# A change to a kernel

A Trainium2 kernel in raw Bass. Each change is traced through the code before it is run; then its result is given, and at the end why.

## The inputs

From the reference program:

~~~python
kernel_name = 'mk_flamingo_gated_d2_seqx_r8_4b876e'
~~~

The reference program's inputs, by name, type and shape:

~~~text
x: float32 [16, 128, 128]
ctx_1024: float32 [16, 77, 128]
g_xattn: float32 [2]
g_ffn: float32 [2]
L0_xattn_W: float32 [128, 128]
L0_xattn_b: float32 [128]
L0_ffn_input_ids: int32 [2, 64]
L0_ffn_gate_w: float32 [16, 128]
L0_ffn_gate_b: float32 [16]
L0_ffn_w13: float32 [16, 128, 128]
L0_ffn_w2: float32 [16, 128, 64]
L0_ffn_w13_s: float32 [128, 128]
L0_ffn_w2_s: float32 [128, 64]
L1_xattn_Wq: float32 [128, 128]
L1_xattn_bq: float32 [128]
L1_xattn_Wk: float32 [128, 128]
L1_xattn_bk: float32 [128]
L1_xattn_Wv: float32 [128, 128]
L1_xattn_bv: float32 [128]
L1_xattn_Wo: float32 [128, 128]
L1_xattn_bo: float32 [128]
L1_ffn_router_w: float32 [8, 128]
L1_ffn_up_proj: float32 [8, 128, 256]
L1_ffn_down_proj: float32 [8, 128, 128]
~~~

## The kernel

This version passes the check below. Parts that the changes do not touch are left out, as marked.

~~~python
from contextlib import ExitStack
import concourse.bass as bass
from concourse import mybir
F32 = mybir.dt.float32
F32R = mybir.dt.float32r
ALU = mybir.AluOpType
ACT = mybir.ActivationFunctionType
AX = mybir.AxisListType.X
P = 128
NB = 16
S = 77
GB = 4
NG = NB // GB
GT = GB * P
# ... lines 15 to 27 left out
START = 1
# ... lines 29 to 50 left out
class Moe:
    def __init__(self, name, phase, experts, topk, units, shared, scale, x_base, lo_base, route_base):
        self.name, self.phase, self.E, self.K = name, phase, experts, topk
        self.units, self.shared, self.scale = units, shared, scale
        self.W = experts + 8 - topk
        self.x_base, self.lo_base, self.route_base = x_base, lo_base, route_base
def flamingo(nc, x, ctx, g_xattn, g_ffn, w0, b0, gate_w, gate_b, w13, w2, w13_s, w2_s,
             wq, bq, wk, bk, wv, bv, wo, bo, router_w, up, down, ident, vs_seed, out, comb_rows):
    with ExitStack() as stack:
        at = [16512]
        def sb(name, shape, dt=F32, offset=None):
            size = 4
            for n in shape[1:]:
                size *= n
            if offset is None:
                offset = at[0]
                at[0] += -(-size // 32) * 32
            place[name] = offset
            return nc.alloc_sbuf_tensor_at(name, shape, dt, offset=offset)
        place = {}
        def psum(name, shape=(P, 512)):
            return stack.enter_context(nc.psum_tensor(name, list(shape), F32))
        def sem(name):
            return stack.enter_context(nc.semaphore(name))
# ... lines 75 to 77 left out
        xf = sb("xf", [P, GT], F32, place["xl"])
        KS = sb("KS", [P, NB * HK], F32R)
        wraw = sb("wraw", [P, 4, P], F32, place["KS"])
        w13raw = sb("w13raw", [P, 17 * P], F32, place["KS"] + 16 * P)
        w2raw = sb("w2raw", [P, NB * 64 + 128], F32, place["KS"] + 16 * P + 4 * 17 * P)
# ... lines 83 to 85 left out
        UPH = sb("UPH", [P, 8 * 2 * P], F32R, place["WBH"])
        UPL = sb("UPL", [P, 8 * 2 * P], F32R, place["WBL"])
        W2T = sb("W2T", [P, 9, P])
        sg = sb("sg", [P, 2, GT])
        hb = sb("hb", [P, 2, GT])
        hs = sb("hs", [64, GT])
        PX = sb("PX", [P, 2, HK], F32, place["sg"])
        kr = sb("kr", [P, NHG, NB * S])
        QS = sb("QS", [P, NHG * GT], F32R, place["kr"])
        VX = sb("VX", [P, 2 * NC * P + 320], F32, place["kr"] + 4 * NHG * GT)
        CN = sb("CN", [P, NB, P])
        upraw = sb("upraw", [P, 8 * 2 * P], F32, place["CN"])
        cT = sb("cT", [P, NB * S])
        downw = sb("downw", [P, 8, P], F32, place["cT"])
        MT = sb("MT", [P, NB * S + 48])
        pt = sb("pt", [P, NC * P], F32, place["MT"])
        Vn = sb("Vn", [P, NB, P])
        bctx = sb("bctx", [1, NB * S])
        ct = sb("ct", [P, P], F32, place["bctx"])
        CR = sb("CR", [P, RING, GT], F32, place["CN"])
        RK = sb("RK", [P, NHG, 6, 32], F32R)
        RQ = sb("RQ", [P, NHG, 5, 32], F32R, None)
        I = sb("I", [P, P])
        xn = sb("xn", [P, GT])
        WX = sb("WX", [P, 3, P])
        WQH = sb("WQH", [P, P], F32R)
        WQL = sb("WQL", [P, P], F32R)
        W0 = sb("W0", [P, P])
        graw = sb("graw", [24, P])
        GW = sb("GW", [P, 48], F32R)
        kf = sb("kf", [P, GS], F32, place["sg"])
        kh = sb("kh", [P, GS], F32R, place["sg"] + 1 * 1280)
        kl = sb("kl", [P, GS], F32R, place["sg"] + 2 * 1280)
        PA = sb("PA", [P, GS], F32, place["sg"] + 3 * 1280)
        ptA = sb("ptA", [S, GT], F32, place["sg"] + 4 * 1280)
        qf = sb("qf", [P, GT], F32, place["W2T"])
        qh = sb("qh", [P, GT], F32R, place["W2T"] + 4 * GT)
        qf0 = sb("qf0", [P, GT], F32, place["MT"])
        qh0 = sb("qh0", [P, GT], F32R, place["MT"] + 4 * GT)
# ... lines 125 to 130 stand in the diff
        mask4 = sb("mask4", [P, HG])
        ones = sb("ones", [1, P])
        cols = sb("cols", [P, 4])
        tg = sb("tg", [P, 4])
        mhalf = sb("mhalf", [P, GB])
        st = sb("st", [P, GB, 6])
        mv = sb("mv", [P, GB, 2])
        ve = sb("ve", [P, GB])
        rstd = sb("rstd", [P, GB])
        amax = sb("amax", [P, GB])
        asum = sb("asum", [P, 3, GB])
        cmx = sb("cmx", [P, NHG, HG])
        ql = sb("ql", [P, GT], F32R, place["bctx"] + 4 * GT)
        lgt = sb("lgt", [P, GB, 16])
# ... lines 145 to 156 left out
        bank = [psum(f"bank{i}") for i in range(5)]
        Ybank = psum("Ybank", (P, 2 * 512))
        Tb = psum("Tb")
        bC = [Ybank[:, 0:GT], Ybank[:, GT:2 * GT], bank[4], Tb]
        bOut = [bank[3], Ybank[:, GT:2 * GT]]
        bR0 = [Ybank[:, 0:GT], Tb[:]]
        bVn = [Ybank[:, 0:GT], Ybank[:, GT:2 * GT], bank[3], bank[4]]
        Gb, Ub, Eb = bank[0:2], bank[2:4], bank[4]
        in_id, in_ctx, in_x0, in_x, in_small, in_w, in_w0, in_b0, in_gw, in_col = map(sem, (
            "in_id", "in_ctx", "in_x0", "in_x", "in_small", "in_w", "in_w0", "in_b0", "in_gw", "in_col"))
        gw_hi = sem("gw_hi")
        in_w13, in_w2, in_up, in_seed, in_vs = map(sem, ("in_w13", "in_w2", "in_up", "in_seed", "in_vs"))
        built = sem("built")
        d_set = sem("d_set")
        tg_rdy = sem("tg_rdy")
        su_mm, su_a, su_d = map(sem, ("su_mm", "su_a", "su_d"))
        stats, aggr, var_rdy, rstd_rdy, xn_rdy, xnT, xh_rdy, xl_rdy, x_done = map(sem, (
            "stats", "aggr", "var_rdy", "rstd_rdy", "xn_rdy", "xnT", "xh_rdy", "xl_rdy", "x_done"))
        a_sc, a_max, a_exp, a_ptr, a_ptc, a_sum, a_rec, a_r, a_pv = map(sem, (
            "a_sc", "a_max", "a_exp", "a_ptr", "a_ptc", "a_sum", "a_rec", "a_r", "a_pv"))
        v_mm, v_done, k_mm, k_f, k_h, k_l, rk_mm, kr_done, ks_done = map(sem, (
            "v_mm", "v_done", "k_mm", "k_f", "k_h", "k_l", "rk_mm", "kr_done", "ks_done"))
        route = {n: sem("route_" + n) for n in (
            "mm", "add", "act", "tanh", "pair", "z", "score", "vals", "top", "keep", "rep", "msk", "w", "sum", "rec",
            "comb", "tr", "rdy")}
        rows_out = sem("rows_out")
        ring_in = [sem(f"ring_in{r}") for r in range(RING)]
        q_mm, q_f, q_h, q_l, qs_mm, qs_done, bo_add = map(sem, (
            "q_mm", "q_f", "q_h", "q_l", "qs_mm", "qs_done", "bo_add"))
# ... lines 186 to 192 stand in the diff
        mD = Moe("D", 3, 8, 2, 8, 0, 1.0, 8, 8, 4)
        for m in (mB, mD):
            m.g_done, m.u_done = sem(m.name + "_gate"), sem(m.name + "_up")
            m.dn, m.y_cp, m.y_tr = sem(m.name + "_down"), sem(m.name + "_y_copied"), sem(m.name + "_y_turned")
            m.s_done, m.t2 = sem(m.name + "_silu"), sem(m.name + "_gated")
            m.h_done = sem(m.name + "_hidden")
        mB.wh, mB.wl, mB.wd, mB.vals, mB.rep, mB.keep = WBH, WBL, W2T, valsB, repB, keepB
        mD.wh, mD.wl, mD.wd, mD.vals, mD.rep, mD.keep = UPH, UPL, downw, valsD, repD, keepD
        mB.gcol, mB.ucol = (lambda k: k * P), (lambda k: (8 + k) * P)
        mD.gcol, mD.ucol = (lambda k: 2 * k * P), (lambda k: (2 * k + 1) * P)
        mB.gw, mD.gw = 0, 32
        mB.per, mD.per = 2, 1
        mB.ring_in0, mD.ring_in0 = 0, 16 * mB.per * NG * mB.units // RING
        mB.tg, mD.tg = 2, 3
        passed = {e: sem(f"passed_{n}") for e, n in (
            (nc.vector, "dve"), (nc.tensor, "pe"), (nc.gpsimd, "pool"))}
        def wait_apart(eng, semaphore, value):
            eng.wait_ge(semaphore, value)
            eng.sem_inc(passed[eng], 1)
        def slot(g):
            return (g % 2) * GT
        def used(g, k):
            return not (isinstance(g, int) and g == 0 and k < 2)
        pieces = value_pieces()
        block = stack.enter_context(nc.Block())
        @block.sync
        def _(sp):
# ... lines 220 to 244 left out
            for h, c, row, key, n in pieces:
                col = c * VW + (h % UH - chunk_head(c)) * HD
                sp.dma_start(VS[row:row + n, :, col:col + HD],
                             Vn[key:key + n, :, h * HD:(h + 1) * HD]).then_inc(in_vs, 16)
            def weight_rows(m, g):
                sp.wait_ge(route["rdy"], m.route_base + g + 1)
                at = comb_rows[m.route_base + g]
                for t in range(GB):
                    sp.dma_start(at[0:m.E, t * P:(t + 1) * P], ct[32 * t:32 * t + m.E, :]).then_inc(rows_out, 16)
                sp.wait_ge(rows_out, 16 * GB * (m.route_base + g + 1))
                for k in range(m.units):
                    if m.units * g + k >= RING:
                        sp.wait_ge(m.h_done, START + m.units * g + k - RING + 1)
# ... lines 258 to 268 left out
            sp.wait_ge(mB.h_done, START + NG * mB.units)
# ... lines 270 to 273 left out
            for g in range(NG):
                weight_rows(mD, g)
            for g in range(NG):
                sp.wait_ge(x_done, START + mD.x_base + g + 1)
# ... lines 278 to 281 left out
        def _(pool):
# ... lines 283 to 299 left out
            def spread_keys(g, split_terms):
                for s in split_terms:
                    keys = kr[:, s, bass.ds(g * GS, GS)].rearrange("p (b k) -> p b k", b=GB)
                    dst = KS[:, bass.ds(g * (GB * HK), GB * HK)].rearrange(
# ... lines 304 to 332 left out
            def split_up(n):
                part = bass.ds(n * 512, 512)
                nc.gpsimd.tensor_copy(UPH[:, part], upraw[:, part]).then_inc(up_split, 1)
                wait_apart(pool, up_split, 2 * n + 1)
                nc.gpsimd.tensor_tensor(UPL[:, part], upraw[:, part], UPH[:, part].bitcast(F32),
                                        ALU.subtract).then_inc(up_split, 1)
            def add_bo(g):
                wait_apart(pool, xn_rdy, 2 * NG + g + 1)
                xg = X[:, bass.ds(g * GT, GT)].rearrange("p (b d) -> p b d", b=GB)
                nc.gpsimd.tensor_tensor(xg, xg, tgbo[:].unsqueeze(1).to_broadcast([P, GB, P]),
                                        ALU.add).then_inc(bo_add, 1)
            def norm_apply(n, g):
                wait_apart(pool, xnT, n - 1)
                rows = [xn[:].rearrange("p (b d) -> p b d", b=GB),
                        X[:, bass.ds(g * GT, GT)].rearrange("p (b d) -> p b d", b=GB)]
                nc.gpsimd.tensor_tensor(rows[0], rows[1], mv[:, :, 0:1].to_broadcast([P, GB, P]),
                                        ALU.subtract).then_inc(centred, 1)
                wait_apart(pool, centred, n - 2 * NG - 1)
                nc.gpsimd.tensor_tensor(rows[0], rows[0], rstd[:].unsqueeze(2).to_broadcast([P, GB, P]),
                                        ALU.mult).then_inc(xn_rdy, 1)
            def place_values(n, par, first=False):
                if not first:
                    wait_apart(pool, c_pv, START + n - 1)
                src = VS[:, bass.ds(n, 1), :].rearrange("p a (u j d) -> p (a u) j d", u=NU, j=CU)
# ... lines 357 to 367 left out
            def c_body(g, last):
                for t in range(GB):
# ... lines 370 to 375 left out
                    if t == GB - 1 and not last:
                        inv_std(2 * NG + 3 + g)
                        norm_apply(2 * NG + 3 + g, (g + 2) % NG)
            pool.wait_ge(in_seed, 32)
            pool.wait_ge(in_vs, 16 * len(pieces))
            place_values(0, 0, first=True)
            inv_std(2 * NG + 2)
            norm_apply(2 * NG + 2, 1)
            pool.wait_ge(mB.dn, START + NG * mB.units)
# ... lines 385 to 391 left out
        def _(pe):
            mm, tr = nc.tensor.matmul, nc.tensor.transpose
            for s in (rk_mm, a_ptr, a_pv, mB.dn, mD.dn, mB.y_tr, mD.y_tr, c_tr, c_pv, c_wo):
# ... lines 395 to 409 left out
            for g in range(NG):
                pe.wait_ge(su_a, g + 1)
                mm(bank[g][:, 0:GS], W0[:], cT[:, g * GS:(g + 1) * GS], start=True, stop=True).then_inc(su_mm, 1)
            pe.wait_ge(in_b0, 16)
            for g in range(NG):
# ... lines 415 to 419 left out
                mm(bC[g][0:1, 0:GS], cols[:, 0:1], cT[:, g * GS:(g + 1) * GS],
# ... lines 421 to 444 left out
            for g in range(NG):
# ... lines 446 to 448 left out
                for t in range(GB):
                    b = g * GB + t
                    i = mm(bVn[g][0:S, t * P:(t + 1) * P], cT[:, b * S:(b + 1) * S], WX[:, 1, :], start=True, stop=True)
                i.then_inc(v_mm, 1)
            bT, bK, bO, bV = bank[1], bank[2], bank[4], (bank[0], bank[3])
            def a_scores(g):
                pe.wait_ge(xh_rdy, g + 1)
                mm(Ybank[:, bass.ds(slot(g), GS)], ones[0:1, :], bctx[0:1, bass.ds(g * GS, GS)], start=True, stop=False,
                   skip_group_check=True)
                for t in range(GB):
                    i = mm(Ybank[:, bass.ds(slot(g) + t * S, S)], xf[:, t * P:(t + 1) * P],
                           MT[:, bass.ds(g * GS + t * S, S)], start=False, stop=t == GB - 1, skip_group_check=True)
                i.then_inc(a_sc, 1)
            def a_keys(g):
                mm(bK[:, 0:GS], WX[:, 0, :], cT[:, bass.ds(g * GS, GS)], start=True, stop=True).then_inc(k_mm, 1)
            def a_repeat(g, terms):
                if terms[0] == 0:
                    pe.wait_ge(k_l, g + 1)
                for s in terms:
                    pe.wait_ge(kr_done, START + NHG * g + max(0, s - 1))
                    mm(bV[s % 2][:, 0:GS], RK[:, s, 2:6, :].rearrange("p a b -> p (a b)"), kh[:], start=True, stop=False)
                    mm(bV[s % 2][:, 0:GS], RK[:, s, 0:4, :].rearrange("p a b -> p (a b)"), kl[:],
# ... lines 471 to 477 left out
            def a_mix(g):
                pe.wait_ge(a_ptc, START + g + 1)
                pe.wait_ge(x_done, START + g)
                for t in range(GB):
                    i = mm(bO[:, t * P:(t + 1) * P], ptA[:, t * P:(t + 1) * P],
                           CN[0:S, bass.ds(g * GB + t, 1), :].rearrange("p a d -> p (a d)"), start=True, stop=True)
# ... lines 484 to 499 left out
                a_keys(g + 1)
                a_repeat(g, (2, 3))
            def split3(dst, w, col, xs, inc):
                for n, (wp, xp) in enumerate(((w[0], xh), (w[0], xl), (w[1], xh))):
                    i = mm(dst, wp[:, col:col + P], xp[:, bass.ds(xs, GT)], start=n == 0, stop=n == 2)
                i.then_inc(inc, 1)
            def m_gate(m, g, k):
                split3(Gb[k % 2][:], (m.wh, m.wl), m.gcol(k), slot(g), m.g_done)
            def m_linear(m, g, k):
                split3(Ub[k % 2][:], (m.wh, m.wl), m.ucol(k), slot(g), m.u_done)
            def m_up(m, g, k, ring=True):
                if ring:
                    pe.wait_ge(m.t2, m.units * g + k - 1)
                if k == 0:
                    pe.wait_ge(xl_rdy, m.lo_base + g + 1)
# ... lines 515 to 532 stand in the diff
                for t in range(GB):
                    i = tr(to[:, t * P:(t + 1) * P], ysb[:, t * P:(t + 1) * P], I[:])
                i.then_inc(m.y_tr, 1)
            def m_logits(m, g):
                pe.wait_ge(xl_rdy, m.lo_base + g + 1)
                for t in range(GB):
                    at, own = slot(g) + t * P, 2 * m.E * t
                    mm(Tb[:, own:own + 2 * m.E], xh[:, at:at + P], GW[:, m.gw:m.gw + 2 * m.E], start=True, stop=False)
                    i = mm(Tb[:, own:own + m.E], xl[:, at:at + P], GW[:, m.gw:m.gw + m.E], start=False, stop=True)
                i.then_inc(route["mm"], 1)
            def m_route_T(m, g):
                pe.wait_ge(route["comb"], m.route_base + g + 1)
                tr(Tb[:, 0:P], comb[:].rearrange("p t e -> p (t e)"), I[:]).then_inc(route["tr"], 1)
            def m_body(m, g, nxt, then=None):
                more = nxt is not None and nxt[1] is m
                route_next = nxt is not None and nxt[1] is not None
                for k in range(m.units):
                    if k + 2 < m.units:
                        m_up(m, g, k + 2)
                    elif more:
                        m_up(m, g + 1, k + 2 - m.units)
                    if k == 0 and m.shared:
# ... lines 555 to 568 stand in the diff
                        then(k)
            a_probs_T(0)
            a_keys(0)
            with pe.Fori(0, NG - 2) as g:
                a_body(g, True, True)
            a_body(NG - 2, True, True)
            m_logits(mB, 0)
            a_mix(NG - 1)
            a_repeat(NG - 1, range(NHG))
            m = mB
            pe.wait_ge(kr_done, START + NG * NHG)
            m_up(m, 0, 0, ring=False)
            m_route_T(m, 0)
            m_up(m, 0, 1, ring=False)
            pe.wait_ge(x_done, START + NG)
            m_body(m, 0, (NG + 2, m, 1))
            for g in range(1, NG - 1):
                m_body(m, g, (NG + g + 2, m, g + 1))
            bS3 = [bank[0], bank[1], bank[2], bank[0]]
            bP = [bank[4], Ybank[:, 0:GT], bank[4]]
            def c_query(g):
                pe.wait_ge(xl_rdy, NG + g + 1)
                for n, (wp, xp) in enumerate(((WQH, xh), (WQH, xl), (WQL, xh))):
                    i = mm(Tb[:], wp[:], xp[:, bass.ds(slot(g), GT)], start=n == 0, stop=n == 2)
                i.then_inc(q_mm, 1)
            def c_repeat(g, s):
# ... lines 595 to 597 left out
                mm(Tb[:], RQ[:, s, 1:5, :].rearrange("p a b -> p (a b)"), qh[:], start=True, stop=False)
                mm(Tb[:], RQ[:, s, 0:4, :].rearrange("p a b -> p (a b)"), ql[:],
                   start=False, stop=True).then_inc(qs_mm, 1)
            def c_repeat_first(s):
# ... lines 602 to 605 left out
                mm(bR0[s % 2], RQ[:, s, 1:5, :].rearrange("p a b -> p (a b)"), qh0[:], start=True, stop=False)
                mm(bR0[s % 2], RQ[:, s, 0:4, :].rearrange("p a b -> p (a b)"), ql[:],
                   start=False, stop=True).then_inc(qs_mm, 1)
            def c_scores(g, t, s, first=False):
# ... lines 610 to 619 left out
                mm(bS3[s][:, 0:HG * S], q, KS[:, bass.ds(n * HK + s * HG * S, HG * S)],
# ... lines 621 to 630 left out
            def c_mix(g, t, u, first):
# ... lines 632 to 639 left out
                for c in range(u * CU, (u + 1) * CU):
                    w = chunk_rows(c)
                    v = (t % 2 * NC + c) * P
                    i = mm(bOut[t % 2][:, u * P:(u + 1) * P], VX[0:w, v:v + P], pt[0:w, c * P:(c + 1) * P],
# ... lines 644 to 646 left out
            def c_project(g, t):
                n = GB * g + t
                pe.wait_ge(c_norm, START + n + 1)
                mm(bOut[t % 2][:, 2 * P:3 * P], OTs[:], WX[:, 2, :], start=True, stop=True).then_inc(c_wo, 1)
            def c_body(g, first, last):
                for t in range(GB):
# ... lines 653 to 655 left out
                    for s in range(3):
# ... lines 657 to 665 left out
                        if s == 2 and t == 1:
                            if not last:
                                c_query(g + 1)
                            else:
                                m_logits(mD, 0)
                        if s == 2 and end:
                            m_route_T(mD, 0)
                    if end:
# ... lines 674 to 676 left out
                        m_gate(mD, 0, 0)
                        m_linear(mD, 0, 0)
# ... lines 679 to 690 left out
                    if end:
                        m_gate(mD, 0, 1)
# ... lines 693 to 696 left out
            def c_ahead(k):
# ... lines 698 to 705 left out
                if k == mB.units - 1:
                    pe.wait_ge(ks_done, NG * NHG * HG)
                    pe.wait_ge(mB.h_done, START + mB.units * (NG - 1) + mB.units)
                    for s in range(3):
                        c_scores(0, 0, s, first=True)
            m_body(mB, NG - 1, (2 * NG + 1, None, 0), c_ahead)
# ... lines 712 to 718 left out
            m_linear(mD, 0, 1)
            c_project(NG - 1, GB - 1)
            m = mD
            m_body(m, 0, (3 * NG + 2, m, 1))
            for g in range(1, NG - 1):
                m_body(m, g, (3 * NG + g + 2, m, g + 1))
            m_body(m, NG - 1, None)
            m_turn(m, NG - 1, Eb)
        @block.scalar
        def _(act):
            A = nc.scalar.activation
            for s in (kr_done, a_ptc, c_ev, mB.y_cp, mD.y_cp):
# ... lines 731 to 734 left out
            for g in range(NG):
                act.wait_ge(su_mm, g + 1)
                A(cT[:, g * GS:(g + 1) * GS], bank[g][:, 0:GS], ACT.Copy).then_inc(su_a, 1)
            act.wait_ge(su_mm, 5)
            A(WQH[:], bank[4][:, 0:P], ACT.Copy).then_inc(su_a, 1)
            A(WX[:].rearrange("p a d -> p (a d)"), bank[4][:, P:4 * P], ACT.Copy).then_inc(su_a, 1)
            for g in range(NG):
                act.wait_ge(su_mm, 7 + g)
                A(MT[:, g * GS:(g + 1) * GS], bank[g][:, 0:GS], ACT.Copy).then_inc(su_a, 1)
            act.wait_ge(in_small, 16 * 5)
            A(tg[:], tg[:], ACT.Tanh).then_inc(tg_rdy, 1)
            act.wait_ge(in_col, 32)
            A(cols[:, 1:2], cols[:, 1:2], ACT.Copy, scale=QSCALE).then_inc(tg_rdy, 1)
            for n in range(5):
                act.wait_ge(su_mm, 15 + n)
                w = (min(17, 4 * n + 4) - 4 * n) * P
                A(WBH[:, 4 * n * P:4 * n * P + w], bank[n][:, 0:w], ACT.Copy).then_inc(su_a, 1)
            act.wait_ge(xnT, 1)
            A(xf[:], Tb[:], ACT.Copy).then_inc(xh_rdy, 1)
            for n in range(3):
                act.wait_ge(su_mm, 20 + n)
                w = min(9, 4 * n + 4) - 4 * n
                A(W2T[:, 4 * n:4 * n + w, :].rearrange("p a d -> p (a d)"), bank[n][:, 0:w * P],
                  ACT.Copy).then_inc(su_a, 1)
            def norm_hi(n, dst):
                act.wait_ge(xnT, n)
                A(dst, Tb[:], ACT.Copy).then_inc(xh_rdy, 1)
            norm_hi(2, xf[:])
            def a_exps(g):
                act.wait_ge(a_max, g + 1)
                act.wait_ge(a_ptr, START + g)
                for t in range(GB):
                    i = A(PA[:, t * S:(t + 1) * S], Ybank[:, bass.ds(slot(g) + t * S, S)], ACT.Exp,
                          bias=amax[:, t:t + 1])
                i.then_inc(a_exp, 1)
            def a_probs(g):
                act.wait_ge(a_ptr, START + g + 1)
                act.wait_ge(a_pv, START + g)
                A(ptA[:], bank[1][0:S, :], ACT.Copy).then_inc(a_ptc, 1)
            def a_body(g, nxt, more):
                act.wait_ge(k_mm, g + 1)
                A(kf[:], bank[2][:, 0:GS], ACT.Identity, bias=cols[:, 2:3]).then_inc(k_f, 1)
                act.wait_ge(k_f, g + 1)
                act.wait_ge(rk_mm, START + NHG * g)
                A(kh[:], kf[:], ACT.Copy).then_inc(k_h, 1)
# ... lines 780 to 783 left out
                for s in range(NHG):
                    act.wait_ge(rk_mm, START + NHG * g + s + 1)
                    A(kr[:, s, bass.ds(g * GS, GS)], bank[3 * (s % 2)][:, 0:GS], ACT.Copy).then_inc(kr_done, 1)
                    if s == 0 and nxt is not None:
                        norm_hi(g + 3, nxt)
                    if s == 1 and more:
                        a_probs(g + 1)
            def m_silu(m, g, k):
                act.wait_ge(m.g_done, m.units * g + k + 1)
                if used(g, k):
                    act.wait_ge(m.h_done, START + m.units * g + k - 1)
                A(sg[:, k % 2, :], Gb[k % 2][:], ACT.Silu).then_inc(m.s_done, 1)
            def m_route_act(m, g):
                if m is mB:
                    act.wait_ge(route["add"], g + 1)
                    A(score[:], lgt[:], ACT.Tanh, scale=0.5).then_inc(route["act"], 1)
            def m_route_tanh(m, g):
                if m is mD:
                    act.wait_ge(route["z"], g + 1)
                    A(score[:, :, 0:8], lgt[:, :, 0:8], ACT.Tanh, scale=0.5).then_inc(route["tanh"], 1)
            def m_route_copy(m, g, first=False):
                act.wait_ge(route["tr"], m.route_base + g + 1)
                if not first:
                    act.wait_ge(rows_out, 16 * GB * (m.route_base + g))
                A(ct[:], Tb[:, 0:P], ACT.Copy).then_inc(route["rdy"], 1)
            def m_y_copy(m, g):
                act.wait_ge(m.dn, START + m.units * (g + 1))
                act.wait_ge(m.y_tr, START + g)
                A(ysb[:], Ybank[:, bass.ds(slot(g), GT)], ACT.Identity, scale=tg[:, m.tg:m.tg + 1]).then_inc(m.y_cp, 1)
            def m_body(m, g, nxt, then=None, begun=0):
                for k in range(m.units):
                    if k >= begun:
                        m_silu(m, g, k)
                    if then:
                        then(k)
                    if k == 1 and used(g, 0):
                        m_y_copy(m, g - 1)
# ... lines 821 to 828 stand in the diff
                        m_route_act(nxt[1], nxt[2])
                    if nxt is not None and nxt[1] is not None and k == m.units - 3:
                        m_route_tanh(nxt[1], nxt[2])
                    if nxt is not None and nxt[1] is not None and k == m.units - 2:
                        m_route_copy(nxt[1], nxt[2])
            a_exps(0)
            a_probs(0)
            with act.Fori(0, NG - 2) as g:
                a_body(g, xf[:], True)
# ... lines 838 to 843 stand in the diff
            m_body(m, 0, (NG + 2, m, 1), begun=2)
            with act.Fori(1, NG - 1) as g:
                m_body(m, g, (NG + g + 2, m, g + 1))
            def c_query(g, to=qf):
                act.wait_ge(q_mm, g + 1)
                if to is qf:
                    act.wait_ge(q_l, g)
                A(to[:], Tb[:], ACT.Identity, bias=cols[:, 1:2], scale=QSCALE).then_inc(q_f, 1)
            def c_repeat(g, s, src=Tb):
                act.wait_ge(qs_mm, NHG * g + s + 1)
                A(QS[:, s * GT:(s + 1) * GT], src[:], ACT.Copy).then_inc(qs_done, 1)
            bSa = [bank[0], bank[1], bank[2], bank[0]]
            def c_exps(g, t, s, first=False):
                n = GB * g + t
                p = PX[:, t % 2, s * HG * S:(s + 1) * HG * S]
                if s in BIAS_EXP:
# ... lines 860 to 862 left out
                    for h in range(HG):
                        i = A(p[:, h * S:(h + 1) * S], bSa[s][:, h * S:(h + 1) * S], ACT.Exp,
                              bias=cmx[:, s, h:h + 1])
                else:
                    act.wait_ge(c_sub, len(SUB_EXP) * n + SUB_EXP.index(s) + 1)
                    i = A(p, p, ACT.Exp)
                i.then_inc(c_exp, 1)
            bPa = [bank[4], Ybank[:, 0:GT], bank[4]]
            def c_copy(g, t, r):
# ... lines 872 to 875 left out
                A(pt[:, 4 * r * P:4 * r * P + w], bPa[r][:, 0:w], ACT.Copy).then_inc(c_ev, 1)
            def c_sums(g, t):
                n = GB * g + t
                act.wait_ge(c_pv, START + n + 1)
                act.wait_ge(c_rs, START + n)
                A(sumT[0:UD, :], bOut[t % 2][UD:P, 0:P], ACT.Copy)
                A(sumT[UD:P, :], bOut[t % 2][0:UD, P:2 * P], ACT.Copy).then_inc(c_sum, 1)
            def c_body(g, first, last):
                for t in range(GB):
                    n1 = (g, t + 1) if t + 1 < GB else (g + 1, 0)
                    if t or not first:
                        c_sums(*((g, t - 1) if t else (g - 1, GB - 1)))
# ... lines 888 to 893 left out
                    if t == GB - 1 and last:
                        m_route_tanh(mD, 0)
                        m_route_copy(mD, 0)
# ... lines 897 to 901 left out
                    if t == 0:
                        norm_hi(2 * NG + 2 + g, xh[:, bass.ds(slot(g + 1), GT)])
            def c_ahead(k):
                if k == 4:
                    c_query(0, qf0)
                if k == 6:
                    act.wait_ge(ks_done, NG * NHG * HG)
                    c_repeat(0, 0, bR0[0])
                    c_repeat(0, 1, bR0[1])
                if k == 7:
                    c_repeat(0, 2, bR0[0])
                    c_repeat(0, 3, bR0[1])
            m_body(m, NG - 1, (2 * NG + 1, None, 0), c_ahead)
            m_y_copy(m, NG - 1)
            for s in range(NHG):
                c_exps(0, 0, s, first=True)
            c_body(0, True, False)
# ... lines 919 to 927 stand in the diff
                m_body(m, g, (3 * NG + g + 2, m, g + 1))
            m_body(m, NG - 1, None)
            m_y_copy(m, NG - 1)
        @block.vector
        def _(dve):
            V = nc.vector
            for s in (x_done, mB.h_done, mD.h_done, c_norm, c_fin, c_rs):
                dve.sem_inc(s, START)
            dve.wait_ge(in_id, 16)
            dve.wait_ge(built, 1)
            heads = I[:].rearrange("p (s r) -> p s r", s=NHG)
            for n in (2, 3):
                V.tensor_copy(RK[:, :, n, :], heads)
            for n in (1, 3):
# ... lines 942 to 944 left out
            def xt(g, t):
                return X[:, bass.ds(g * GT + t * P, P)]
            def norm_stats(n, g):
                for t in range(GB):
                    i = V.bn_stats(st[:, t, :], xt(g, t))
                i.then_inc(stats, 1)
                wait_apart(dve, stats, n)
                for t in range(GB):
                    i = V.bn_aggr(mv[:, t, :], st[:, t, :])
                i.then_inc(aggr, 1)
                dve.wait_ge(aggr, n)
                V.tensor_scalar(ve[:], mv[:, :, 1], EPS, None, ALU.add).then_inc(var_rdy, 1)
            def norm_apply(n, g, first=False):
                dve.wait_ge(rstd_rdy, n)
                if not first:
                    dve.wait_ge(xnT, n - 1)
                for t in range(GB):
                    i = V.tensor_scalar(xn[:, t * P:(t + 1) * P], xt(g, t), mv[:, t, 0:1], rstd[:, t:t + 1],
                                        ALU.subtract, ALU.mult)
                i.then_inc(xn_rdy, 1)
            def norm_lo(n, g):
                dve.wait_ge(xh_rdy, n)
                V.tensor_tensor(xl[:, bass.ds(slot(g), GT)], Tb[:], xh[:, bass.ds(slot(g), GT)].bitcast(F32),
                                ALU.subtract).then_inc(xl_rdy, 1)
            dve.wait_ge(in_x0, 16)
            norm_stats(1, 0)
            norm_apply(1, 0, first=True)
            dve.wait_ge(su_a, 6)
            V.tensor_tensor(WQL[:], bank[4][:, 0:P], WQH[:].bitcast(F32), ALU.subtract).then_inc(su_d, 1)
            dve.wait_ge(su_mm, 6)
            for m in (mB, mD):
# ... lines 976 to 978 left out
            for m in (mB, mD):
                i = V.tensor_tensor(GW[:, m.gw + m.E:m.gw + 2 * m.E], Tb[:, m.gw // 2:m.gw // 2 + m.E],
                                    GW[:, m.gw:m.gw + m.E].bitcast(F32), ALU.subtract)
# ... lines 982 to 985 left out
            for n in range(5):
# ... lines 987 to 989 left out
                V.tensor_tensor(WBL[:, c:c + w], bank[n][:, 0:w], WBH[:, c:c + w].bitcast(F32),
                                ALU.subtract).then_inc(su_d, 1)
            dve.wait_ge(in_x, 16 * (NG - 1))
            def values(g):
                dve.wait_ge(v_mm, g + 1)
                V.tensor_tensor(Vn[0:S, g * GB:(g + 1) * GB, :], bVn[g][0:S, :].rearrange("p (b d) -> p b d", b=GB),
                                bvr[0:S, :].unsqueeze(1).to_broadcast([S, GB, P]), ALU.add).then_inc(v_done, 1)
            norm_stats(2, 1)
# ... lines 998 to 1000 left out
            norm_apply(2, 1)
            def a_maxima(g):
                dve.wait_ge(a_sc, g + 1)
                sc = Ybank[:, bass.ds(slot(g), GS)].rearrange("p (t k) -> p t k", t=GB)
                V.tensor_reduce(amax[:], sc, AX, ALU.max, negate=True).then_inc(a_max, 1)
            def a_body(g, nxt, more, stats_of=None):
                dve.wait_ge(a_exp, g + 1)
                V.reduce_sum(asum[:, 0, :], PA[:].rearrange("p (t k) -> p t k", t=GB), AX).then_inc(a_sum, 1)
                if more and nxt is not None:
                    norm_apply(g + 3, nxt)
                    a_maxima(g + 1)
                dve.wait_ge(k_h, g + 1)
                V.tensor_tensor(kl[:], kf[:], kh[:].bitcast(F32), ALU.subtract).then_inc(k_l, 1)
# ... lines 1014 to 1017 left out
                if stats_of is not None:
                    norm_stats(g + 4, stats_of)
# ... lines 1020 to 1032 left out
            def route_add(m, g):
                n = m.route_base + g + 1
                dve.wait_ge(route["mm"], n)
                lg = Tb[:, 0:GB * 2 * m.E].rearrange("p (t u e) -> p t e u", t=GB, u=2)
                if m is mB:
# ... lines 1038 to 1040 left out
            def route_vals(m, g):
                if m is mB:
# ... lines 1043 to 1047 left out
            def route_top(m, g):
                n = m.route_base + g + 1
# ... lines 1050 to 1053 left out
            def route_pick(m, g):
                n = m.route_base + g + 1
                dve.wait_ge(route["top"], n)
                if m is mD:
                    V.reduce_sum(rsm[:, 0, :], top[:, :, 0:2], AX).then_inc(route["pair"], 1)
                V.tensor_copy(m.keep[:, :, 0:m.K], top[:, :, 0:m.K]).then_inc(route["keep"], 1)
                if m is mD:
                    dve.wait_ge(route["pair"], g + 1)
                    V.scalar_tensor_tensor(out=lgt[:, :, 0:8], in0=m.vals[:, :, 0:8], scalar=2.0,
                                           in1=rsm[:, 0, :].unsqueeze(2).to_broadcast([P, GB, 8]),
                                           op0=ALU.mult, op1=ALU.subtract).then_inc(route["z"], 1)
# ... lines 1065 to 1068 left out
            def route_weights(m, g):
                n = m.route_base + g + 1
# ... lines 1071 to 1073 left out
                if m is mD:
                    dve.wait_ge(route["tanh"], g + 1)
                    V.tensor_scalar(score[:, :, 0:E], score[:, :, 0:E], 0.5, 0.5, ALU.mult,
                                    ALU.add).then_inc(route["score"], 1)
                    dve.wait_ge(route["msk"], n)
                    dve.wait_ge(route["score"], n)
                    V.tensor_tensor(comb[:, :, 0:E], comb[:, :, 0:E], score[:, :, 0:E], ALU.mult).then_inc(route["comb"], 1)
                    return
                dve.wait_ge(route["msk"], n)
                V.tensor_tensor(comb[:, :, 0:E], comb[:, :, 0:E], score[:, :, 0:E], ALU.mult).then_inc(route["w"], 1)
                dve.wait_ge(route["w"], n)
                V.reduce_sum(rsm[:, 0, :], comb[:, :, 0:E], AX).then_inc(route["sum"], 1)
                dve.wait_ge(route["sum"], n)
                V.reciprocal(rsm[:, 1, :], rsm[:, 0, :]).then_inc(route["rec"], 1)
                dve.wait_ge(route["rec"], n)
# ... lines 1089 to 1098 stand in the diff
                    dve.wait_ge(m.dn, START + m.units * g + k - 1)
                V.tensor_tensor(hb[:, k % 2, :], sg[:, k % 2, :], CR[:, k % RING, :], ALU.mult).then_inc(m.h_done, 1)
            def m_update(m, g, src):
# ... lines 1102 to 1122 stand in the diff
                        route_add(nm, ng)
                    if nm is not None and k == 3:
                        route_vals(nm, ng)
                        route_top(nm, ng)
                    if nm is not None and k == 4:
# ... lines 1128 to 1135 stand in the diff
            values(2)
            values(3)
            dve.wait_ge(tg_rdy, 1)
            V.tensor_scalar(WX[:, 2, :], WX[:, 2, :], tg[:, 1:2], None, ALU.mult).then_inc(wo_rdy, 1)
            V.tensor_scalar(tgbo[:], tgbo[:], tg[:, 1:2], None, ALU.mult).then_inc(d_set, 1)
            norm_stats(3, 2)
            with dve.Fori(0, NG - 3) as g:
                a_body(g, g + 2, True, g + 3)
            dve.wait_ge(x_done, START + 1)
            a_body(NG - 3, NG - 1, True, 0)
            a_body(NG - 2, 0, True)
            norm_lo(NG + 1, 0)
# ... lines 1148 to 1154 stand in the diff
                dve.wait_ge(q_f, g + 1)
                dve.wait_ge(qs_mm, NHG * g)
                V.tensor_copy(high[:], whole[:]).then_inc(q_h, 1)
            def c_split_low(g, whole=qf, high=qh):
                dve.wait_ge(q_h, g + 1)
                V.tensor_tensor(ql[:], whole[:], high[:].bitcast(F32), ALU.subtract).then_inc(q_l, 1)
            bSd = [bank[0], bank[1], bank[2], bank[0]]
            def c_max(g, t, s):
                n = GB * g + t
                dve.wait_ge(c_sc, NHG * n + s + 1)
                V.tensor_reduce(cmx[:, s, :], bSd[s][:, 0:HG * S].rearrange("p (h k) -> p h k", h=HG), AX, ALU.max,
                                negate=True).then_inc(c_mx, 1)
            def c_center(g, t, s, first=False):
                n = GB * g + t
# ... lines 1169 to 1191 left out
            def c_body(g, first, last):
                for t in range(GB):
# ... lines 1194 to 1207 left out
                    if end:
                        route_weights(mD, 0)
# ... lines 1210 to 1213 left out
                    if t == GB - 1 and not last:
                        norm_stats(2 * NG + 3 + g, (g + 2) % NG)
# ... lines 1216 to 1221 left out
                    if t == 2 and last:
                        route_add(mD, 0)
                        route_top(mD, 0)
                        route_pick(mD, 0)
                    if t == 0 and first:
                        m_update(mB, NG - 1, Tb)
                    if end:
                        c_final(g, t - 1)
            def c_ahead(k):
                if k == 4:
                    c_split_high(0, qf0, qh0)
                    c_split_low(0, qf0, qh0)
                if k == mB.units:
                    for s in range(3):
# ... lines 1236 to 1255 stand in the diff
        'L0_ffn_w13', 'L0_ffn_w2', 'L0_ffn_w13_s', 'L0_ffn_w2_s', 'L1_xattn_Wq', 'L1_xattn_bq', 'L1_xattn_Wk',
        'L1_xattn_bk', 'L1_xattn_Wv', 'L1_xattn_bv', 'L1_xattn_Wo', 'L1_xattn_bo', 'L1_ffn_router_w',
        'L1_ffn_up_proj', 'L1_ffn_down_proj']
def kernel(**inputs):
    import numpy as _np
    import concourse.bacc as _bacc
    from concourse import mybir as _mybir
    from concourse.bass_utils import run_bass_kernel_spmd as _run
    seed = _np.zeros((P, NC * P), _np.float32)
    for h, c, row, _, n in value_pieces():
        ones = c * P + (1 - h // UH) * UD + h % UH * HD
        seed[row:row + n, ones:ones + HD] = 1.0
    consts = {'ident': _np.eye(P, dtype=_np.float32), 'vs_seed': seed}
    nc = _bacc.Bacc("TRN2", target_bir_lowering=False, num_devices=1)
# ... lines 1270 to 1279 left out
~~~

## The check

Each version is built for the chip and then run in the instruction-level simulator with its race detector on. The run must end, and the outputs must be finite and agree with the reference within bounds. A version can fail by a data race, a semaphore race, a deadlock, NaN or inf, wrong values, a read of memory that it has not written, or a refusal by the build. The simulator fills memory that was never written with NaN and refuses most reads of bytes that still belong to an earlier tile. The race detector takes semaphore waits and drains, with what follows from them, as order. Queue order serves between TensorE's matmuls and transposes, except in the row-tile case below; on another engine it does not order a compute instruction's write after an earlier compute instruction's read, whatever the distance. It also counts as data races, when nothing orders them, two engines on one PSUM bank and 32-partition quadrant, reads included; two matmuls from different row tiles of one tiling mode into one bank and quadrant; and two Pool instructions in which different Q7 cores both read or both write the same 16 partitions, the cores being counted from each operand's start partition. A wait on an engine's compute instruction covers its earlier compute instructions. Most reads of SBUF or PSUM bytes last written under another tensor's name are refused, padding included.

## Change 1, to the kernel above

~~~diff
--- before.py
+++ after.py
@@ -125,6 +125,8 @@
         sumT = sb("sumT", [P, P], F32, place["Vn"])
         recT = sb("recT", [P, P], F32, place["Vn"] + 4 * P)
         OTs = sb("OTs", [P, P], F32, place["Vn"] + 8 * P)
+        hst = sb("hst", [P, GT], F32R, place["Vn"] + 16 * P)
+        W2S = sb("W2S", [P, 2, P], F32R, place["Vn"] + 32 * P)
         bvr = sb("bvr", [P, P])
         tgbo = sb("tgbo", [P, P])
         gbr = sb("gbr", [P, 16])
@@ -186,7 +188,8 @@
         c_sc, c_mx, c_sub, c_exp, c_tr, c_ev, c_pv, c_sum, c_rs, c_norm, c_wo, c_fin = map(sem, (
             "c_sc", "c_mx", "c_sub", "c_exp", "c_tr", "c_ev", "c_pv", "c_sum", "c_rs", "c_norm", "c_wo", "c_fin"))
         vs_zero, vx_rdy, wo_rdy = sem("vs_zero"), sem("vx_rdy"), sem("wo_rdy")
-        sh_up, sh_silu, sh_hid = map(sem, ("sh_up", "sh_silu", "sh_hid"))
+        sh_up, sh_silu, sh_hid, sh_hi, sh_lo = map(sem, ("sh_up", "sh_silu", "sh_hid", "sh_hi", "sh_lo"))
+        w2s_hi, w2s_lo = sem("w2s_hi"), sem("w2s_lo")
         up_split, centred = sem("up_split"), sem("centred")
         stored = sem("stored")
         mB = Moe("B", 1, 16, 4, 8, 1, 2.5, 4, 0, 0)
@@ -515,18 +518,17 @@
                 m_gate(m, g, k)
                 m_linear(m, g, k)
             def m_down(m, g, k):
-                if k == m.units:
-                    wait_apart(pe, sh_hid, g + 1)
-                else:
-                    wait_apart(pe, m.h_done, START + m.units * g + k + 1)
+                wait_apart(pe, m.h_done, START + m.units * g + k + 1)
                 if k == 0:
                     pe.wait_ge(m.y_cp, START + g - 1)
-                rows = slice(0, 64) if k == m.units else slice(0, P)
-                rhs = hs[:] if k == m.units else hb[:, k % 2, :]
-                i = mm(Ybank[:, bass.ds(slot(g), GT)], m.wd[rows, k, :], rhs,
-                       start=k == 0, stop=k == m.units - 1, skip_group_check=True)
-                if k < m.units:
-                    i.then_inc(m.dn, 1)
+                mm(Ybank[:, bass.ds(slot(g), GT)], m.wd[:, k, :], hb[:, k % 2, :], start=k == 0,
+                   stop=k == m.units - 1, skip_group_check=True).then_inc(m.dn, 1)
+            def shared_down(g):
+                pe.wait_ge(w2s_lo, 1)
+                wait_apart(pe, sh_lo, g + 1)
+                for n in range(2):
+                    mm(Ybank[:, bass.ds(slot(g), GT)], W2S[:, n, :], hst[:], start=False, stop=False,
+                       skip_group_check=True)
             def m_turn(m, g, to):
                 pe.wait_ge(m.y_cp, START + g + 1)
                 pe.wait_ge(x_done, START + m.x_base + g)
@@ -555,14 +557,17 @@
                         pe.wait_ge(x_done, START + m.x_base + g - 1)
                         split3(Eb[:], (m.wh, m.wl), 2 * m.units * P, slot(g), sh_up)
                     if k == 0 and nxt is not None:
+                        pe.wait_ge(route["rdy"], m.route_base + g + 1)
                         norm_T(nxt[0])
                     if k == 1 and route_next:
                         m_logits(nxt[1], nxt[2])
                     if k == 5 and route_next:
                         m_route_T(nxt[1], nxt[2])
                     m_down(m, g, k)
+                    if k == 3 and m.shared:
+                        shared_down(g)
                     if k == 1 and m.shared:
-                        m_down(m, g, m.units)
+                        pe.wait_ge(sh_hid, g + 1)
                     if k == 1 and used(g, 0):
                         m_turn(m, g - 1, Eb)
                     if then:
@@ -821,8 +826,13 @@
                     if k == 2 and m.shared:
                         act.wait_ge(sh_up, g + 1)
                         if used(g, 0):
-                            act.wait_ge(m.dn, START + m.units * (g - 1) + 3)
+                            act.wait_ge(sh_lo, g)
                         A(hs[:], Eb[64:P, :], ACT.Silu).then_inc(sh_silu, 1)
+                    if k == 3 and m.shared:
+                        act.wait_ge(sh_hid, g + 1)
+                        if used(g, 0):
+                            act.wait_ge(m.dn, START + m.units * (g - 1) + 5)
+                        A(hst[0:64, :], hs[:], ACT.Copy).then_inc(sh_hi, 1)
                     if nxt is not None and k == 2:
                         norm_hi(nxt[0], xh[:, bass.ds(slot(nxt[2]), GT)])
                     if nxt is not None and nxt[1] is not None and k == 3:
@@ -838,6 +848,8 @@
             a_body(NG - 2, xh[:, 0:GT], True)
             a_body(NG - 1, None, False)
             m = mB
+            act.wait_ge(in_vs, 16 * len(pieces))
+            A(W2S[:, 0, :], W2T[:, 8, :], ACT.Copy).then_inc(w2s_hi, 1)
             m_silu(m, 0, 0)
             m_route_copy(m, 0, first=True)
             m_silu(m, 0, 1)
@@ -919,9 +931,9 @@
             with act.Fori(1, NG - 1) as g:
                 c_body(g, False, False)
             c_body(NG - 1, False, True)
-            c_sums(NG - 1, GB - 1)
             m_silu(mD, 0, 0)
             m_silu(mD, 0, 1)
+            c_sums(NG - 1, GB - 1)
             m = mD
             m_body(m, 0, (3 * NG + 2, m, 1), begun=2)
             with act.Fori(1, NG - 1) as g:
@@ -1089,10 +1101,11 @@
                 V.scalar_tensor_tensor(out=comb[:, :, 0:E], in0=comb[:, :, 0:E], scalar=m.scale,
                                        in1=rsm[:, 1, :].unsqueeze(2).to_broadcast([P, GB, E]),
                                        op0=ALU.mult, op1=ALU.mult).then_inc(route["comb"], 1)
-            def m_hidden(m, g, k):
+            def m_gated(m, g, k):
                 dve.wait_ge(m.s_done, m.units * g + k + 1)
                 dve.wait_ge(m.u_done, m.units * g + k + 1)
                 V.tensor_tensor(sg[:, k % 2, :], sg[:, k % 2, :], Ub[k % 2][:], ALU.mult).then_inc(m.t2, 1)
+            def m_weighted(m, g, k):
                 dve.wait_ge(m.t2, m.units * g + k + 1)
                 dve.wait_ge(ring_in[k % RING], 16 * m.per * (2 * g + k // RING) + m.ring_in0 + 16 * m.per)
                 if used(g, k):
@@ -1102,21 +1115,24 @@
                 dve.wait_ge(m.y_tr, START + g + 1)
                 xg = X[:, bass.ds(g * GT, GT)]
                 V.tensor_tensor(xg, src[:], xg, ALU.add).then_inc(x_done, 1)
-            def m_body(m, g, nxt, then=None, stats_of=None):
+            def m_body(m, g, nxt, then=None, stats_of=None, apply_next=True, begun=0):
                 for k in range(m.units):
-                    m_hidden(m, g, k)
+                    if k >= begun:
+                        m_gated(m, g, k)
+                    m_weighted(m, g, k)
                     if then:
                         then(k)
                     if k == 1 and m.shared:
                         dve.wait_ge(sh_silu, g + 1)
                         V.tensor_tensor(hs[:], hs[:], Eb[0:64, :], ALU.mult).then_inc(sh_hid, 1)
+                    if k == 2 and m.shared:
+                        dve.wait_ge(sh_hi, g + 1)
+                        V.tensor_tensor(hst[64:P, :], hs[:], hst[0:64, :].bitcast(F32), ALU.subtract).then_inc(sh_lo, 1)
                     if k == 2 and used(g, 0):
                         m_update(m, g - 1, Eb)
                     if nxt is None:
                         continue
                     n, nm, ng = nxt
-                    if k == 0:
-                        norm_apply(n, ng)
                     if k == 1:
                         norm_lo(n, ng)
                     if nm is not None and k == 2:
@@ -1128,8 +1144,10 @@
                         route_pick(nm, ng)
                     if nm is not None and k == 5:
                         route_weights(nm, ng)
-                    if stats_of is not None and k == m.units - 1:
+                    if stats_of is not None and k == m.units - 2:
                         norm_stats(n + 1, stats_of)
+                    if stats_of is not None and apply_next and k == m.units - 1:
+                        norm_apply(n + 1, stats_of)
                 if then:
                     then(m.units)
             a_maxima(0)
@@ -1148,7 +1166,12 @@
             a_body(NG - 1, None, False)
             norm_stats(NG + 2, 1)
             m = mB
-            m_body(m, 0, (NG + 2, m, 1), stats_of=2)
+            dve.wait_ge(w2s_hi, 1)
+            V.tensor_tensor(W2S[:, 1, :], W2T[:, 8, :], W2S[:, 0, :].bitcast(F32), ALU.subtract).then_inc(w2s_lo, 1)
+            m_gated(m, 0, 0)
+            norm_apply(NG + 2, 1)
+            m_gated(m, 0, 1)
+            m_body(m, 0, (NG + 2, m, 1), stats_of=2, begun=2)
             with dve.Fori(1, NG - 1) as g:
                 m_body(m, g, (NG + g + 2, m, g + 1), stats_of=(g + 2) % NG)
             def c_split_high(g, whole=qf, high=qh):
@@ -1236,20 +1259,23 @@
                         c_max(0, 0, s)
                         if s in SUB_EXP:
                             c_center(0, 0, s, first=True)
-            m_body(m, NG - 1, (2 * NG + 1, None, 0), c_ahead, stats_of=1)
+            m_body(m, NG - 1, (2 * NG + 1, None, 0), c_ahead, stats_of=1, apply_next=False)
             c_max(0, 0, 3)
             c_center(0, 0, 3, first=True)
             c_body(0, True, False)
             with dve.Fori(1, NG - 1) as g:
                 c_body(g, False, False)
             c_body(NG - 1, False, True)
+            norm_stats(3 * NG + 2, 1)
+            m = mD
+            m_gated(m, 0, 0)
             c_reciprocal(NG - 1, GB - 1)
             c_normalize(NG - 1, GB - 1)
             c_final(NG - 1, GB - 1)
-            norm_stats(3 * NG + 2, 1)
-            m = mD
+            norm_apply(3 * NG + 2, 1)
             for g in range(NG - 1):
-                m_body(m, g, (3 * NG + g + 2, m, g + 1), stats_of=g + 2 if g + 2 < NG else None)
+                m_body(m, g, (3 * NG + g + 2, m, g + 1), stats_of=g + 2 if g + 2 < NG else None,
+                       begun=0 if g else 1)
             m_body(m, NG - 1, None)
             m_update(m, NG - 1, Eb)
 _INS = ['x', 'ctx_1024', 'g_xattn', 'g_ffn', 'L0_xattn_W', 'L0_xattn_b', 'L0_ffn_gate_w', 'L0_ffn_gate_b',
~~~

### Trace

1. Hunks in order.
 - New SBUF views `hst` at Vn+2048 and `W2S` at Vn+4096.
 - New semaphores `sh_hi`, `sh_lo`, `w2s_hi`, `w2s_lo`.
 - PE: `m_down` loses its shared case. `shared_down` adds two F32R matmuls into Ybank after k=3. There is a new wait on `route["rdy"]` before `norm_T`, and a bare `sh_hid` wait at k=1.
 - ACT: the `hs` guard becomes `sh_lo`. `hst[0:64]` is written at k=3, and `W2S[:,0]` before phase B. `c_sums(NG-1,3)` moves after two silus.
 - DVE: `m_hidden` is split into `m_gated` and `m_weighted`. `hst[64:P]` is written at k=2, `norm_stats` moves to k=6, and `norm_apply(n+1)` to k=7. `W2S[:,1]` is new, and the entries to phases B and D are reordered.

2. Space. Vn is 16*128*4 = 8192 bytes. sumT, recT and OTs use 0..1536, `hst` 2048..4096 and `W2S` 4096..5120. They are disjoint and add nothing to the total. Vn is written by `values` on DVE and read by the VS DMAs. ACT waits `in_vs, 16 * len(pieces)` before its first write there, so both are ordered. DVE writes follow `w2s_hi` and `sh_hi`, which inherit that.

3. Can the `in_vs` wait hang? The VS DMAs stand in the SP stream before `weight_rows` is ever called, so they precede every phase B wait visible there. They need values from DVE, produced before `a_body`. ACT waits only after its last `a_body`. The SP lines before the DMAs are left out; nothing printed ties them to phase B.

4. `W2S` sources. ACT wrote W2T itself and reads block 8 later. Is that read ordered? `act.wait_ge(k_f, g + 1)` waits on a later ACT instruction, which covers the W2T copies. DVE reads W2T and `W2S[:,0]` after `w2s_hi`. PE waits `w2s_lo`. `qf` and `qh` overlay W2T bytes 0..4096; block 8 starts at 4096.

5. The arithmetic of `shared_down`. `hst` stacks hi on partitions 0..63 and lo on 64..127; each matmul contracts all 128. The result is (Whi+Wlo)·(hi+lo) only if W2T[64:128, 8, :] repeats W2T[0:64, 8, :]. The old code read only rows 0:64. The printed facts are that `w2raw` has `NB * 64 + 128` columns and that the ACT copy takes all P partitions of the ninth block. The load and the transposes are left out. A 128-column ninth block for a 64-wide shared expert fits a weight loaded twice; a half-loaded block turned whole would have read unwritten bytes. This stays an assumption, not a finding.

6. Operand legality. The ACT copy is 0..63 to 0..63. The DVE subtract has both SBUF inputs starting at partition 0 and its output at 64, so it avoids the quadrant hazard that the Trainium skill's VectorE page describes for two SBUF inputs. Both matmul operands are F32R. `start=False` falls after k=0 set the bits of the same Ybank slot, and k=7 still comes after.

7. `hst` reuse, g=1. ACT waits `m.dn >= START + 0 + 5`, that is m_down(0,4), issued after shared_down(0). So both matmuls are done. DVE follows through `sh_hi`=2. For g=3 the wait is START+21, which is m_down(2,4). This closes too.

8. `hs` reuse, g=1, k=2: ACT waits `sh_lo >= 1`. DVE's subtract waited `sh_hi`, which also covers ACT's own copy reading `hs`. After the last body PX slot 1 overlays `hs`, but its first ACT exp needs later DVE maxima or centring, which cover both readers.

9. Cycle check in one body.
 - PE k=0 issues m_up(2) and the shared split3; k=1 issues m_up(3) and then waits `sh_hid`.
 - ACT: silu(2) needs h_done(0), then it writes hs. DVE k=1 multiplies it, giving `sh_hid`.
 - ACT: silu(3) needs g_done(3), already issued by PE, and h_done(1), already done. Then hst, giving `sh_hi`.
 - DVE k=2: m_gated(2) needs silu(2) and u_done(2), then the subtract gives `sh_lo`. PE k=3 takes it.
 No cycle appears. m_turn writes Eb only after `sh_hid`, so both Eb readers have finished.

10. Tb with the earlier `norm_apply`. norm_T would otherwise overwrite Tb before ACT copies it to `ct`. The added `pe.wait_ge(route["rdy"], m.route_base + g + 1)` asks 1 for B,0: met by ACT's copy between silu 0 and 1, whose `route["tr"]` PE issued earlier. B,3 asks 4, from k=6 of body 2. D,0 asks 5, from the last c_body. All are reachable.

11. Norm numbering. B bodies use n = 6, 7, 8, 9. norm_apply(6) is explicit, and 7, 8, 9 come from k=7 of bodies 0, 1, 2. Body 3 has `apply_next=False`, and Pool applies 10. In D, 14 is explicit; 15 and 16 come from bodies 0 and 1; body 2 has `stats_of` None. Each occurs once. Stats for X0 in body 2 follow m_update(0) in body 1; stats for X1 in body 3 follow m_update(1) in body 2.

12. Overwrites in norms. mv and st are rewritten at k=6 after norm_lo(n) waited `xh_rdy`, which follows xnT, which follows xn_rdy of the earlier apply. xn is rewritten after `xnT, n`. Pool's rstd follows var_rdy, which covers DVE's preceding reads. Pool's add_bo(0) waits for xn_rdy 9, and X0's last stats and apply precede xn_rdy 9. Pool's middle lines are left out, so its place of inv_std(n+1) cannot be checked; nothing printed makes it need body g+1.

13. Phase B entry: m_gated(0,1) precedes m_weighted(0,0). The sg slots are distinct. Silu(0,1) does not depend on h_done, since used(0,1) is false. norm_apply(6) between them waits rstd 6 and xnT 5, both earlier. `begun=2` skips exactly the two done.

14. Phase D entry. ACT silus now write sg (bytes 0..4096 of PX slot 0) before c_sums(3,3). Token 14 used slot 0 and token 15 slot 1, which starts at 4*HK. With 16 heads HK would be 1232, starting slot 1 at 4928. g_done from PE follows the slot 0 transposes. m_gate(mD,0,1) lies inside c_body, so it needs no c_sums(3,3). DVE's m_gated(0,0) needs s_done 1, from ACT's first silu after c_body, and u_done 1, issued in c_body. It reads bank 2, while the silus read 0 and 1. The sums then feed reciprocal, normalize and c_project as before. `begun=1` skips one.

15. DVE stats for X1 now precede c_final(3,3), which touches X3 only. ve and mv reuse after Pool's norm 13 is ordered by route_add(mD,0), which needs logits and xl_rdy 13.

16. Weighing. No race, cycle or miscounted wait was found. The riskiest new access is the 128-partition contraction in `shared_down`. Its ordering closes with `wait_apart(pe, sh_lo, g + 1)` and the dn+5 guard; its values rest on rows 64..127 of W2T block 8 being a copy, in unseen lines. If they are not, wrong values would come first. The forecast is a pass.

Verdict before the run: it passes the check (chance of passing: 77 in 100).

### Result

The version passed the check. It also gave the right result on a Trainium2 chip.

## Why change 1 passed

A near version failed with a data race:

~~~text
PsumBankConflict: PSUM bank conflict (core 0): PE WRITE(Tb) and the earlier Activation READ(Tb) both use PSUM bank 7, partitions 0-31, and nothing orders them: the earlier instruction is Activation instruction #78 and engine PE is only synchronized with Activation instructions through #77.
Prior Instruction I-2986 : ACT Activation wait:S[route_tr]>=1 out=[dt.float32@ct_78_set:[[128, 128], [1, 128]]] in=[dt.float32@Tb_set:[[512, 128], [1, 128]], 0, 1, 0] func=ActivationFunctionType.Copy  update:S[route_rdy]++1
[cut]
~~~

From that version to this one:

~~~diff
--- before.py
+++ after.py
@@ -558,4 +558,5 @@
                         split3(Eb[:], (m.wh, m.wl), 2 * m.units * P, slot(g), sh_up)
                     if k == 0 and nxt is not None:
+                        pe.wait_ge(route["rdy"], m.route_base + g + 1)
                         norm_T(nxt[0])
                     if k == 1 and route_next:
~~~

The easy break is PSUM bank Tb. ACT's `m_route_copy(m, 0, first=True)` reads it into `ct`, and PE's `norm_T(nxt[0])` then writes it.

The kernel before the change ordered the two indirectly. DVE's first `m_hidden` waited on `ring_in`. The expert rows arrive only after SP passes `route["rdy"]`, which that ACT copy increments. `norm_apply(n, ng)` came after that wait, so `norm_T`, which needs the new `xn`, came after the copy.

The change puts `norm_apply(NG + 2, 1)` right after `m_gated(m, 0, 0)`, ahead of any `ring_in` wait. That path then shows only the silu issued before the copy. The message fits exactly: PE is "only synchronized with Activation instructions through #77", and the reader is #78, the copy updating `route_rdy`. The PE writer is likely `norm_T`.

`pe.wait_ge(route["rdy"], m.route_base + g + 1)` closes it directly. It asks 1 to 4 in phase B and 5 to 7 in phase D, and ACT has issued each copy without needing that `norm_T`. The rule, two engines on one bank and quadrant unordered, comes from the message; the Trainium skill's PSUM page calls it a real collision. The near version on a chip: not run.

The trace in hindsight. The forecast was right. Step 10 decided it: it states that `norm_T` "would otherwise overwrite Tb before ACT copies it" and closes with the added wait. It does not say which path had given that order: `ring_in`, which step 13 passes over.

One figure in step 15 is false. `m_logits(mD, 0)` waits `xl_rdy` at `m.lo_base + g + 1`, which is 9, not 13: the norm is number 13, but `xl_rdy` does not count the norms of phase A. The order that the step draws from this wait still holds. 

Step 5 rested on left-out lines, the load and turning of the ninth block. The correct outputs in the check and on the chip fit rows 64 to 127 being the needed copy, but do not settle it. Steps 3 and 12 rested on unseen SP and Pool lines; the pass shows no hang or race there in the simulator. The final weighing named the contraction as riskiest, while the near version broke at Tb.

To carry over. When a producer is moved ahead of a semaphore wait, list every order which that wait gave indirectly, here the ACT read of Tb before the PE transpose into it, and find the line that now gives it.
